# A change to a kernel

A Trainium2 kernel in Tile for eight cores. Each change is traced through the code before it is run; then its result is given, and at the end why.

## The inputs

From the reference program:

~~~python
kernel_name = 'mk_prb_d1_jaxref_r8_add70f'
~~~

The reference program's inputs, by name, type and shape, before any split over the cores:

~~~text
L0_attn_hidden_states: bfloat16 [4, 1024, 128]
L0_attn_W_q: bfloat16 [128, 128]
L0_attn_W_k: bfloat16 [128, 128]
L0_attn_W_v: bfloat16 [128, 128]
L0_attn_W_b: bfloat16 [128, 4]
L0_attn_conv_w_q: bfloat16 [128, 4]
L0_attn_conv_w_k: bfloat16 [128, 4]
L0_attn_conv_w_v: bfloat16 [128, 4]
L0_attn_fir_short_w: bfloat16 [4, 32, 3]
L0_attn_fir_long_w: bfloat16 [4, 32, 31]
L0_attn_W_fuse1: bfloat16 [512, 256]
L0_attn_b_fuse1: bfloat16 [256]
L0_attn_W_fuse2: bfloat16 [256, 16]
L0_attn_b_fuse2: bfloat16 [16]
L0_attn_others_log_tau: bfloat16 [4]
L0_attn_norm_w: bfloat16 [32]
L0_attn_W_o: bfloat16 [128, 128]
L0_ffn_Wgate: bfloat16 [128, 8]
L0_ffn_bgate: bfloat16 [8]
L0_ffn_W1: bfloat16 [8, 128, 256]
L0_ffn_b1: bfloat16 [8, 256]
L0_ffn_W2: bfloat16 [8, 128, 256]
L0_ffn_b2: bfloat16 [8, 256]
L0_ffn_Wg: bfloat16 [8, 256, 256]
L0_ffn_bg: bfloat16 [8, 256]
L0_ffn_Wl: bfloat16 [8, 256, 256]
L0_ffn_bl: bfloat16 [8, 256]
L0_ffn_W3: bfloat16 [8, 256, 128]
L0_ffn_b3: bfloat16 [8, 128]
~~~

## The kernel

This version passes the check below.

~~~python
import numpy as np
import ml_dtypes
import concourse.bass as bass
import concourse.tile as tile
from concourse import mybir
from concourse.libnrt import PhysicalAddress
from concourse.replica_groups import get_dma_mask_from_physical, logical_to_physical_core_id
BF = mybir.dt.bfloat16
F32 = mybir.dt.float32
ALU = mybir.AluOpType
AF = mybir.ActivationFunctionType
AX = mybir.AxisListType
POOL = mybir.EngineType.Pool
X = "L0_attn_hidden_states"
LEVELS = (2, 4, 8, 16, 32)
DIAG = 4096.0
HALO = 64
N = 512
def input_shard_spec():
    return {X: (("core_a", "core_b"), "hbm", None)}
def _consts():
    i = np.arange(128)
    r, c = i[:, None], i[None, :]
    blocks = {}
    blocks["ident"] = (r == c) * 1.0
    low = (r == c + 1) & (c % 2 == 0)
    blocks["m2l"] = low * 1.0 + (r == c) / DIAG
    blocks["m2u"] = low.T * 1.0 + (r == c) / DIAG
    blocks["dneg"] = (r == c) * -DIAG
    for b in LEVELS[:4]:
        same = (r // (2 * b)) == (c // (2 * b))
        blocks["mu%d" % b] = (same & ((r // b) % 2 == 0) & ((c // b) % 2 == 1)) * 1.0
    blocks["mA"] = (c >= r) * 1.0
    hb = (r // 32) == (c // 32)
    blocks["bo"] = hb * 1.0
    blocks["bo32"] = hb / 32.0
    blocks["rep"] = (r % 32 == c % 32) * 1.0
    blocks["ones"] = np.ones((128, 128))
    blocks["zero"] = np.zeros((128, 128))
    names = list(blocks)
    arr = np.concatenate([blocks[n] for n in names], axis=1).astype(ml_dtypes.bfloat16)
    return names, np.ascontiguousarray(arr)
def _route(arm, rank):
    me = int(arm) % 128
    base = arm.logical - arm.logical % 8
    phys = logical_to_physical_core_id(base + rank, arm.node_id_4)
    pa = PhysicalAddress.from_phys(phys, node_id=arm.node_id_4)
    return dict(pid=pa.pnc, routing_id=pa.rid, dma_engine_mask=get_dma_mask_from_physical(me, phys))
def kernel(tc, ins, outs):
    nc = tc.nc
    V, S, G, PE, SP = nc.vector, nc.scalar, nc.gpsimd, nc.tensor, nc.sync
    I = {k[3:]: v for k, v in ins.items()}
    x = ins[X]
    out = outs[0]
    names, arr = _consts()
    NCONST = arr.shape[1]
    cdram = nc.inline_tensor(arr, name="kconsts")
    from contextlib import ExitStack
    es = ExitStack()
    with es:
        cp = es.enter_context(tc.tile_pool(name="cp", bufs=1))
        wp = es.enter_context(tc.tile_pool(name="wp", bufs=2))
        psA = es.enter_context(tc.tile_pool(name="psA", bufs=4, space=bass.MemoryType.PSUM))
        psF = es.enter_context(tc.tile_pool(name="psF", bufs=3, space=bass.MemoryType.PSUM))
        psO = es.enter_context(tc.tile_pool(name="psO", bufs=1, space=bass.MemoryType.PSUM))
        dp = es.enter_context(tc.tile_pool(name="dp", bufs=1, space=bass.MemoryType.DRAM))
        def ct(name, shape, dt=BF):
            return cp.tile(shape, dt, name=name)
        def pa(dt=F32):
            return psA.tile([128, 512], dt, name="pa", tag="pa")
        def py_():
            return pa()[:, 0:256]
        def pf(dt=F32):
            return psF.tile([128, 512], dt, name="pf", tag="pf")
        x_h = ct("x_h", [HALO, 128])
        x_snd = ct("x_snd", [HALO, 128])
        recvS = ct("recvS", [128, 128])
        recv = ct("recv", [128, 8, 512])
        out_sb = ct("out_sb", [128, 4, 128])
        x_tm = ct("x_tm", [128, 4, 128])
        SP.dma_start(out=x_tm[:], in_=x[0].rearrange("(p t) d -> p t d", t=4))
        S.dma_start(out=x_snd[:], in_=x[0, 512 - HALO:512, :])
        ltau = ct("ltau", [128, 4])
        S.dma_start(out=ltau[:], in_=I["attn_others_log_tau"][:].partition_broadcast(128))
        wz = ct("wz", [128, 512])
        V.memset(wz[:].bitcast(F32), 0.0)
        G.memset(x_h[:].bitcast(F32), 0.0)
        G.memset(recvS[:].bitcast(F32), 0.0)
        G.memset(recv[:, 0:3].bitcast(F32), 0.0)
        V.memset(recv[:, 3:8].bitcast(F32), 0.0)
        ccm = es.enter_context(tc.collective(replica_groups=[list(range(8))], shared_outs=[x_h[:], recvS[:], recv[:]], sems=4))
        semH, semS, semO0, semO1 = ccm.sems
        S.preload_act_table_set("natural_log_exp_and_others")
        po = psO.tile([128, 512], F32, name="po", tag="po")
        for i in range(10):
            PE.matmul(po[:], lhsT=wz[:, 0:128], rhs=wz[:], start=True, stop=True)
        epsb = ct("epsb", [128, 4], F32)
        for i, v in enumerate((1e-5, 2e-6, 1e-6, 0.0)):
            V.memset(epsb[:, i:i + 1], v)
        def rsqrt(dst, src, ei, tmp):
            n = src.shape[0]
            S.activation(tmp, src, AF.Ln, bias=epsb[0:n, ei:ei + 1])
            return S.activation(dst, tmp, AF.Exp, scale=-0.5)
        cb = ct("cb", [128, NCONST])
        idt = ct("idt", [128, 128])
        SP.dma_start(out=idt[:], in_=cdram[:, 0:128])
        C = {n: cb[:, i * 128:(i + 1) * 128] for i, n in enumerate(names)}
        ident = idt[:]
        C["ident"] = ident
        wqkv = ct("wqkv", [128, 3, 128])
        cw = ct("cw", [128, 3, 512])
        ld = ((0, "attn_W_q", "attn_conv_w_q"), (1, "attn_W_k", "attn_conv_w_k"), (2, "attn_W_v", "attn_conv_w_v"))
        for i, w, c in (ld[1], ld[0], ld[2]):
            SP.dma_start(out=wqkv[:, i, :], in_=I[w][:, :])
            SP.dma_start(out=cw[:, i, :], in_=I[c][:, :].rearrange("c j -> (c j)").partition_broadcast(128))
            if i == 1:
                SP.dma_start(out=cb[:], in_=cdram[:, :])
        wb = ct("wb", [128, 4])
        SP.dma_start(out=wb[:], in_=I["attn_W_b"][:, :])
        wgate = ct("wgate", [128, 8])
        SP.dma_start(out=wgate[:], in_=I["ffn_Wgate"][:, :])
        bgate = ct("bgate", [128, 8])
        SP.dma_start(out=bgate[:], in_=I["ffn_bgate"][:].partition_broadcast(128))
        fsw = ct("fsw", [128, 3])
        flw = ct("flw", [128, 31])
        SP.dma_start(out=fsw[:], in_=I["attn_fir_short_w"][:, :, :].rearrange("h c j -> (h c) j"))
        SP.dma_start(out=flw[:], in_=I["attn_fir_long_w"][:, :, :].rearrange("h c j -> (h c) j"))
        W1 = ct("W1", [128, 8, 256])
        W2 = ct("W2", [128, 8, 256])
        Wg = ct("Wg", [128, 8, 2, 256])
        Wl = ct("Wl", [128, 8, 2, 256])
        W3 = ct("W3", [128, 8, 2, 128])
        b3 = ct("b3", [8, 128])
        wf1 = ct("wf1", [128, 4, 256])
        wf2 = ct("wf2", [128, 2, 16])
        bf2 = ct("bf2", [128, 16])
        nw = ct("nw", [128, 1])
        wo = ct("wo", [128, 128])
        brow = ct("brow", [66, 128])
        def load_ffn(lo, hi):
            SP.dma_start(out=W1[:, lo:hi], in_=I["ffn_W1"][lo:hi].rearrange("e h f -> h e f"))
            SP.dma_start(out=W2[:, lo:hi], in_=I["ffn_W2"][lo:hi].rearrange("e h f -> h e f"))
            for Wt, n in ((Wg, "Wg"), (Wl, "Wl"), (W3, "W3")):
                SP.dma_start(out=Wt[:, lo:hi].rearrange("h e k f -> h (e k) f"), in_=I["ffn_" + n][lo:hi].rearrange("e (k h) f -> h (e k) f", h=128))
        for i, n in enumerate(("b1", "b2", "bg", "bl")):
            SP.dma_start(out=brow[16 * i:16 * i + 16, :], in_=I["ffn_" + n][:, :].rearrange("e (k f) -> (e k) f", f=128))
        SP.dma_start(out=brow[64:66, :], in_=I["attn_b_fuse1"][:].rearrange("(k f) -> k f", f=128))
        load_ffn(0, 2)
        SP.dma_start(out=wf1[:], in_=I["attn_W_fuse1"][:, :].rearrange("(k p) f -> p k f", p=128))
        SP.dma_start(out=wf2[:], in_=I["attn_W_fuse2"][:, :].rearrange("(k p) f -> p k f", p=128))
        SP.dma_start(out=bf2[:], in_=I["attn_b_fuse2"][:].partition_broadcast(128))
        load_ffn(2, 5)
        for h in range(4):
            SP.dma_start(out=nw[32 * h:32 * h + 32, :], in_=I["attn_norm_w"][:].rearrange("(c o) -> c o", o=1))
        SP.dma_start(out=wo[:], in_=I["attn_W_o"][:, :])
        SP.dma_start(out=b3[:], in_=I["ffn_b3"][:, :])
        load_ffn(5, 8)
        for arm in tc.SwitchCoreId([POOL], n=128):
            rank = arm.logical % 8
            if rank % 2 == 0:
                ccm.remote_dma(x_h[:], x_snd[:], remote_sem=semH, **_route(arm, rank + 1))
            else:
                src = logical_to_physical_core_id(arm.logical - 1, arm.node_id_4)
                ne = bin(get_dma_mask_from_physical(src, int(arm) % 128)).count("1")
                ccm.wait_inc(semH, ne, acquire=[x_h[:]])
        hp = tc.high_priority(offset=1000000)
        hp.__enter__()
        st = ct("st", [128, 5, 6], F32)
        mv = ct("mv", [128, 5, 2], F32)
        rstd = ct("rstd", [128, 5], F32)
        for t in range(4):
            V.bn_stats(st[:, t], x_tm[:, t, :])
            V.bn_aggr(mv[:, t], st[:, t])
        lnv = ct("lnv", [128, 5], F32)
        lexp = rsqrt(rstd[:, 0:4], mv[:, 0:4, 1], 0, lnv[:, 0:4])
        xn = ct("xn", [128, 5, 128])
        for t in range(4):
            V.tensor_scalar(xn[:, t], x_tm[:, t, :], mv[:, t, 0:1], rstd[:, t:t + 1], ALU.subtract, ALU.mult)
        wf = ct("wf", [128, 3, 4, 128])
        for i in (1, 0, 2):
            G.tensor_mul(wf[:, i], wqkv[:, i, :].unsqueeze(1).to_broadcast([128, 4, 128]),
                         cw[:, i, :].rearrange("p (c j) -> p j c", j=4))
        xnT = ct("xnT", [128, HALO + N])
        xT = ct("xT", [128, N])
        px = pf(BF)
        for t in range(4):
            PE.transpose(px[:, t * 128:(t + 1) * 128], x_tm[:, t], ident)
        with tc.issue_after(lexp.ins):
            S.copy(xT[:].rearrange("d (p t) -> d t p", t=4), px[:].rearrange("d (t p) -> d t p", t=4))
        pn = pa(BF)
        for t in range(4):
            PE.transpose(pn[:, t * 128:(t + 1) * 128], xn[:, t], ident)
        xd = xnT[:, HALO:].rearrange("d (p t) -> d t p", t=4)
        V.tensor_copy(xd[:, 0:2], pn[:, 0:256].rearrange("d (t p) -> d t p", t=2))
        S.copy(xd[:, 2:4], pn[:, 256:512].rearrange("d (t p) -> d t p", t=2))
        for i in range(1):
            PE.matmul(po[:], lhsT=xn[:, 3], rhs=wz[:], start=True, stop=True)
        hst = V.bn_stats(st[0:HALO, 4], x_h[:])
        V.bn_aggr(mv[0:HALO, 4], st[0:HALO, 4])
        hexp = rsqrt(rstd[0:HALO, 4:5], mv[0:HALO, 4:5, 1], 0, lnv[0:HALO, 4:5])
        itau = ct("itau", [128, 4], F32)
        with tc.issue_after(hexp.ins):
            iexp = S.activation(itau[:], ltau[:], AF.Exp, scale=-1.0)
        with tc.issue_after(iexp.ins):
            spre = S.preload_act_table_set("silu_and_others")
        V.tensor_scalar(xn[0:HALO, 4], x_h[:], mv[0:HALO, 4, 0:1], rstd[0:HALO, 4:5], ALU.subtract, ALU.mult)
        xo = xnT[:, HALO:]
        kT = ct("kT", [128, N])
        qT = ct("qT", [128, N])
        VW = 32 + N + 4
        vT = ct("vT", [128, VW])
        def proj_main(i, mk):
            p = mk()
            for j in (3, 2, 1, 0):
                PE.matmul(p[:, 3 - j:], lhsT=wf[:, i, j], rhs=xnT[:, HALO:HALO - 3 + j + N], start=(j == 3), stop=False, skip_group_check=True)
            return p
        def proj_tail(i, p, dst):
            for j in (2, 1, 0):
                PE.matmul(p[:, 0:3 - j], lhsT=wf[:, i, j], rhs=xnT[:, HALO - 3 + j:HALO], start=False, stop=(j == 0), skip_group_check=True)
            return S.activation(dst, p[:], AF.Silu)
        pk = proj_main(1, pa)
        ph = pa(BF)
        PE.transpose(ph[:, 0:HALO], xn[0:HALO, 4], ident[0:HALO, 0:HALO])
        hcp = V.tensor_copy(xnT[:, 0:HALO], ph[:, 0:HALO])
        pq = proj_main(0, pa)
        proj_tail(1, pk, kT[:])
        proj_tail(0, pq, qT[:])
        PE.matmul(po[:], lhsT=C["zero"], rhs=xo, start=True, stop=False, skip_group_check=True)
        def tok(ap, t):
            return ap.rearrange("c (p t) -> c t p", t=4)[:, t, :]
        with tc.issue_after(hcp.ins):
            ftap = ct("ftap", [128, 34])
            V.tensor_copy(ftap[:, 0:31], flw[:])
            V.tensor_copy(ftap[:, 31:34], fsw[:])
            wcol = ct("wcol", [128, 4, 9])
            V.memset(wcol[:], 0.0)
            p = pa()
            ftm = ct("ftm", [128, 4, 34])
            V.tensor_mul(ftm[:], ftap[:].unsqueeze(1).to_broadcast([128, 4, 34]),
                         C["bo"].rearrange("p (h c) -> p h c", c=32)[:, :, 0:1].to_broadcast([128, 4, 34]))
            PE.matmul(p[:, 0:136], lhsT=C["rep"], rhs=ftm[:].rearrange("p h j -> p (h j)"), start=True, stop=True)
            pw = p[:, 0:136].rearrange("p (h j) -> p h j", h=4)
            for k in range(4):
                ks = slice(32 * k, 32 * k + 32)
                n = 8 if k < 3 else 7
                V.tensor_copy(wcol[ks, :, 0:n], pw[ks, :, k:k + 4 * n - 3:4])
                if k < 3:
                    V.tensor_copy(wcol[ks, :, 8:9], pw[ks, :, 31 + k:32 + k])
            wfir = ct("wfir", [128, 36, 32])
            G.tensor_mul(wfir[:], C["rep"][:, 0:32].unsqueeze(1).to_broadcast([128, 36, 32]),
                         wcol[:].rearrange("p h g -> p (h g)").unsqueeze(2).to_broadcast([128, 36, 32]))
        with tc.issue_after(hcp.ins):
            p = pf()
            for t in range(4):
                PE.matmul(p[:, t * 8:(t + 1) * 8], lhsT=tok(xT[:], t), rhs=wgate[:], start=True, stop=True)
            p2 = pf()
            PE.matmul(p2[:, 0:8], lhsT=C["ones"], rhs=wgate[:], start=True, stop=True)
            csg = ct("csg", [128, 8], F32)
            V.tensor_copy(csg[:], p2[:, 0:8])
            bgf = ct("bgf", [128, 8], F32)
            V.tensor_copy(bgf[:], bgate[:])
            gt = ct("gt", [128, 4, 8], F32)
            V.tensor_mul(gt[:], csg[:].unsqueeze(1).to_broadcast([128, 4, 8]), mv[:, 0:4, 0:1].to_broadcast([128, 4, 8]))
            V.tensor_tensor(gt[:], p[:, 0:32].rearrange("p (t e) -> p t e", t=4), gt[:], ALU.subtract)
        def halves(ap, b, which):
            return ap.rearrange("p t (n two b) -> p t n two b", two=2, b=b)[:, :, :, which, :]
        Uo = ct("Uo", [128, 4, 4, 4, 128])
        Yb = ct("Yb", [128, 5, 4, 4, 128])
        def zero_half(ap, b, which):
            f = ap.rearrange("p h t j -> p (h t) j").bitcast(F32)
            return G.memset(halves(f, b // 2, which), 0.0)
        zer = []
        for li, b in enumerate(LEVELS):
            if li < 4:
                zer.append(zero_half(Uo[:, li], b, 0))
                zer.append(zero_half(Yb[:, li], b, 1))
            else:
                zer.append(G.memset(Yb[:, li].bitcast(F32), 0.0))
        for z in zer:
            tc.add_manual_dep(z.ins, hst.ins.name, mybir.DependencyInfo(mybir.DependencyClass.Sync, mybir.DependencyReason.DATA))
        sqk = ct("sqk", [128, N])
        sqq = ct("sqq", [128, N])
        kp = ct("kp", [128, N])
        qn = ct("qn", [128, N])
        I32 = mybir.dt.int32
        def newton(dst, ms, w, nm):
            ni = ct(nm + "i", [128, w], I32)
            ny = ct(nm + "y", [128, w], I32)
            na = ct(nm + "a", [128, w], F32)
            nb = ct(nm + "b", [128, w], F32)
            V.tensor_single_scalar(ni[:], ms.bitcast(I32), 1, ALU.logical_shift_right)
            V.tensor_scalar(ny[:], ni[:], -1.0, 1597463007.0, ALU.mult, ALU.add)
            yc = ny[:].bitcast(F32)
            for k in range(2):
                V.tensor_mul(na[:], yc, yc)
                V.scalar_tensor_tensor(nb[:], na[:], -0.5, ms, ALU.mult, ALU.mult)
                V.scalar_tensor_tensor(dst if k == 1 else yc, nb[:], 1.5, yc, ALU.add, ALU.mult)
        boc = C["bo"].rearrange("p (h c) -> p h c", c=32)[:, :, 0]
        ms = ct("ms", [128, 48], F32)
        th = ct("thb", [128, 16], F32)
        ib = ct("ib", [128, 16], F32)
        pb = pa()
        for t in range(4):
            PE.matmul(pb[:, 4 * t:4 * t + 4], lhsT=xo[:, 128 * t:128 * t + 128], rhs=wb[:], start=True, stop=True)
        with tc.issue_after(spre.ins):
            S.activation(th[:], pb[:, 0:16], AF.Tanh, scale=0.5)
        V.tensor_scalar(th[:], th[:], 0.5, 0.5, ALU.mult, ALU.add)
        V.tensor_scalar(ms[:, 32:48], th[:], 1e-18, None, ALU.max)
        V.reciprocal(ib[:], ms[:, 32:48])
        V.tensor_mul(sqk[:], kT[:], kT[:])
        V.tensor_mul(sqq[:], qT[:], qT[:])
        V.memset(vT[:, 32 + N:], 0.0)
        pv0 = proj_main(2, pf)
        vsilu = proj_tail(2, pv0, vT[:, 32:32 + N])
        p = pf()
        for j in range(4):
            PE.matmul(p[:, 0:32], lhsT=wf[:, 2, j], rhs=xnT[:, HALO - 35 + j:HALO - 3 + j], start=(j == 0), stop=(j == 3))
        with tc.issue_after(vsilu.ins):
            vsilu = S.activation(vT[:, 0:32], p[:, 0:32], AF.Silu)
        ptk = pa(BF)
        for t in range(4):
            PE.transpose(ptk[:, t * 128:(t + 1) * 128], kT[:, t * 128:(t + 1) * 128], ident)
        pss = pa()
        for t in range(4):
            PE.matmul(pss[:, 4 * t:4 * t + 4], lhsT=sqk[:, 128 * t:128 * t + 128], rhs=boc, start=True, stop=True)
        for t in range(4):
            PE.matmul(pss[:, 16 + 4 * t:16 + 4 * t + 4], lhsT=sqq[:, 128 * t:128 * t + 128], rhs=boc, start=True, stop=True)
        bT = ct("bT", [128, 66], F32)
        p = pf(BF)
        PE.transpose(p[:, 0:66], brow[:], ident[0:66, 0:66])
        V.tensor_copy(bT[:], p[:, 0:66])
        hp.__exit__(None, None, None)
        V4 = ct("V4", [128, 4, VW - 4])
        pw_ = pa()
        for i in range(5):
            PE.matmul(pw_[:], lhsT=vT[:, 32:160], rhs=qT[:], start=True, stop=True)
        pe4 = pf()
        for h in range(4):
            hs = slice(32 * h, 32 * h + 32)
            p = pf()
            for k in range(4):
                ks = slice(32 * k, 32 * k + 32)
                PE.matmul(p[ks, :], lhsT=ident[hs, hs], rhs=vT[hs, k:k + 512], start=True, stop=True, tile_position=(32 * h, 32 * k))
            S.copy(V4[:, h, 0:512], p[:])
        for h in range(4):
            for k in range(4):
                ks = slice(32 * k, 32 * k + 32)
                PE.matmul(pe4[ks, 32 * h:32 * h + 32], lhsT=ident[:, 32 * h:32 * h + 32], rhs=vT[:, 512 + k:544 + k], start=True, stop=True, tile_position=(0, 32 * k))
        S.copy(V4[:, :, 512:544], pe4[:, 0:128].rearrange("p (h u) -> p h u", h=4))
        fl = ct("fl", [128, N])
        fs = ct("fs", [128, N])
        for dst, gs in ((fs, (8,)), (fl, tuple(range(8)))):
            p = pf()
            for g in gs:
                u = 30 if g == 8 else 2 + 4 * g
                for h in range(4):
                    PE.matmul(p[32 * h:32 * h + 32, :], lhsT=wfir[:, 9 * h + g], rhs=V4[:, h, u:u + N], start=(g == gs[0]), stop=(g == gs[-1]), tile_position=(0, 32 * h), skip_group_check=True)
            S.copy(dst[:], p[:])
        hp = tc.high_priority(offset=1000000)
        hp.__enter__()
        i2 = names.index("m2l")
        pm = {}
        def dneg(h):
            pm[h] = pa()
            PE.matmul(pm[h][:], lhsT=C["dneg"], rhs=ident.unsqueeze(1).to_broadcast([128, 4, 128]), start=True, stop=False, skip_group_check=True)
        V.scalar_tensor_tensor(ms[:, 0:16], pss[:, 0:16], 1e-6, ib[:], ALU.add, ALU.mult)
        V.tensor_scalar(ms[:, 16:32], pss[:, 16:32], 1e-6, None, ALU.add)
        rr = ct("rr", [128, 48])
        newton(rr[:], ms[:], 48, "n1")
        dneg(0)
        dneg(1)
        Kt = ct("Kt", [128, 4, 128])
        B = ct("B", [128, 4, 4, 64])
        V.tensor_mul(Kt[:].rearrange("p t (h d) -> p t h d", h=4), ptk[:].rearrange("p (t h d) -> p t h d", t=4, h=4)[:, 0:4],
                     rr[:, 0:16].rearrange("p (t h) -> p t h", h=4).unsqueeze(3).to_broadcast([128, 4, 4, 32]))
        p = pa(BF)
        for t in range(4):
            PE.transpose(p[:, t * 128:(t + 1) * 128], Kt[:, t], ident)
        kcp = V.tensor_copy(kp[:, 0:256], p[:, 0:256])
        S.copy(kp[:, 256:512], p[:, 256:512])
        rqx = ct("rqx", [128, 16, 32])
        G.tensor_copy(rqx[:], rr[:, 16:32].unsqueeze(2).to_broadcast([128, 16, 32]))
        G.tensor_copy(B[:, :, :, 32:64], Kt[:].rearrange("p t (h d) -> p t h d", h=4))
        sbt = ct("sbt", [128, 16])
        V.tensor_mul(sbt[:], th[:], rr[:, 32:48])
        with tc.issue_after(kcp.ins):
            V.tensor_mul(gt[:], gt[:], rstd[:, 0:4].unsqueeze(2).to_broadcast([128, 4, 8]))
            V.tensor_add(gt[:], gt[:], bgf[:].unsqueeze(1).to_broadcast([128, 4, 8]))
            m8 = ct("m8", [128, 4, 8], F32)
            for t in range(4):
                V.max(m8[:, t], gt[:, t])
            dd = ct("dd", [128, 4], F32)
            V.tensor_tensor(dd[:], m8[:, :, 0], m8[:, :, 1], ALU.subtract)
            with tc.issue_after(spre.ins):
                S.activation(dd[:], dd[:], AF.Tanh, scale=0.5)
            w2 = ct("w2", [128, 4], F32)
            V.tensor_scalar(w2[:], dd[:], -0.5, 0.5, ALU.mult, ALU.add)
            g1 = ct("g1", [128, 4, 8], F32)
            g2 = ct("g2", [128, 4, 8], F32)
            V.tensor_tensor(g1[:], gt[:], m8[:, :, 0:1].to_broadcast([128, 4, 8]), ALU.is_ge)
            V.tensor_tensor(g2[:], gt[:], m8[:, :, 1:2].to_broadcast([128, 4, 8]), ALU.is_ge)
            V.tensor_mul(g1[:], g1[:], dd[:].unsqueeze(2).to_broadcast([128, 4, 8]))
            V.tensor_mul(g2[:], g2[:], w2[:].unsqueeze(2).to_broadcast([128, 4, 8]))
            comb = ct("comb", [128, 4, 8])
            V.tensor_add(comb[:], g1[:], g2[:])
        TTT = ct("TTT", [128, 4, 1024])
        def Tv(h, w):
            return TTT[:, h, 512 * w:512 * w + 512].rearrange("p (t j) -> p t j", t=4)
        nM = ct("nM", [128, 4, 4, 128])
        AT = ct("AT", [128, 4, 4, 128])
        def bct(ap):
            return ap.unsqueeze(1).to_broadcast([128, 4, ap.shape[-1]])
        def mask_half(ap, b, which):
            m = ap.rearrange("p (n two b) -> p n two b", two=2, b=b)[:, :, which, :]
            return m.unsqueeze(1).to_broadcast([128, 4, 128 // (2 * b), b])
        m2lu = cb[:, i2 * 128:(i2 + 2) * 128]
        for g in range(2):
            for h in (2 * g, 2 * g + 1):
                if h not in pm:
                    dneg(h)
            for t in range(4):
                ts = slice(128 * t, 128 * t + 128)
                for h in (2 * g, 2 * g + 1):
                    hs = slice(32 * h, 32 * h + 32)
                    PE.matmul(pm[h][:, ts], lhsT=kp[hs, ts], rhs=kp[hs, ts], start=False, stop=True, skip_group_check=True)
            for h in (2 * g, 2 * g + 1):
                S.activation(nM[:, h].rearrange("p t j -> p (t j)"), pm[h][:], AF.Copy, scale=-1.0)
                V.tensor_mul(TTT[:, h, 0:1024].rearrange("p (w t j) -> p w t j", w=2, t=4),
                             nM[:, h].unsqueeze(1).to_broadcast([128, 2, 4, 128]),
                             m2lu.rearrange("p (w j) -> p w j", w=2).unsqueeze(2).to_broadcast([128, 2, 4, 128]))
                V.tensor_mul(halves(Uo[:, 0, h], 2, 1), halves(nM[:, h], 2, 1), mask_half(C["mu2"], 2, 1))
        for li, b in enumerate(LEVELS[:4]):
            if li >= 1:
                for h in range(4):
                    G.tensor_mul(halves(Uo[:, li, h], b, 1), halves(nM[:, h], b, 1), mask_half(C["mu%d" % b], b, 1))
        p = pf(BF)
        for t in range(4):
            PE.transpose(p[:, t * 128:(t + 1) * 128], vT[:, 32 + t * 128:32 + (t + 1) * 128], ident)
        with tc.issue_after(kcp.ins):
            V.tensor_mul(B[:, :, :, 0:32], p[:].rearrange("p (t h d) -> p t h d", t=4, h=4)[:, 0:4],
                         sbt[:].rearrange("p (t h) -> p t h", h=4).unsqueeze(3).to_broadcast([128, 4, 4, 32]))
        p = pf()
        for t in range(4):
            PE.matmul(p[:, t * 128:(t + 1) * 128], lhsT=rqx[:, 4 * t:4 * t + 4].rearrange("p h c -> p (h c)"), rhs=ident, start=True, stop=True)
        with tc.issue_after(kcp.ins):
            V.tensor_mul(qn[:], qT[:], p[:])
        combT = ct("combT", [8, N])
        p = pf(BF)
        for t in range(4):
            PE.transpose(p[0:8, t * 128:(t + 1) * 128], comb[:, t], ident)
        S.copy(combT[:].rearrange("e (p t) -> e t p", t=4), p[0:8, :].rearrange("e (t p) -> e t p", t=4))
        cdr = dp.tile([8, N], BF, name="cdr")
        SP.dma_start(out=cdr[:, :], in_=combT[:])
        cbc = ct("cbc", [128, 8, N])
        SP.dma_start(out=cbc[:], in_=cdr[:, :].partition_broadcast(128))
        hp.__exit__(None, None, None)
        def bias(i, e, f):
            c = 16 * i + 2 * e + f
            return bT[:, c:c + 1]
        zz = {}
        ss = {}
        def pick(late):
            return pa() if late else pf()
        def ffn_x(e, late=False):
            z = wp.tile([128, 2, N], BF, name="z", bufs=4)
            zz[e] = z
            for f in range(2):
                fsl = slice(f * 128, (f + 1) * 128)
                p1 = pick(late)
                PE.matmul(p1[:], lhsT=W1[:, e, fsl], rhs=xo, start=True, stop=True)
                x1 = wp.tile([128, N], BF, name="x1", bufs=3)
                S.activation(x1[:], p1[:], AF.Identity, bias=bias(0, e, f))
                p2 = pick(late)
                PE.matmul(p2[:], lhsT=W2[:, e, fsl], rhs=xo, start=True, stop=True)
                if e >= EZ or f == 1:
                    x2 = wp.tile([128, N], BF, name="x2", bufs=3)
                    S.activation(x2[:], p2[:], AF.Identity, bias=bias(1, e, f))
                    (V if e >= EZ else G).tensor_mul(z[:, f], x1[:], x2[:])
                else:
                    V.scalar_tensor_tensor(z[:, f], p2[:], bias(1, e, f), x1[:], ALU.add, ALU.mult)
        def ffn_g(e, after, late=False):
            z = zz[e]
            for f in range(2):
                fsl = slice(f * 128, (f + 1) * 128)
                p1 = pf()
                for k in range(2):
                    PE.matmul(p1[:], lhsT=Wg[:, e, k, fsl], rhs=z[:, k], start=(k == 0), stop=(k == 1))
                sg = wp.tile([128, N], BF, name="sg")
                with tc.issue_after(after.ins):
                    act = S.activation(sg[:], p1[:], AF.Silu, bias=bias(2, e, f))
                sc = wp.tile([128, N], BF, name="sc", bufs=4)
                (V if e == 7 else G).tensor_mul(sc[:], sg[:], cbc[:, e])
                ss[e, f] = sc
            return act
        def ffn_l(e, late=False):
            z = zz[e]
            oo = wp.tile([128, 2, N], BF, name="oo")
            for f in range(2):
                fsl = slice(f * 128, (f + 1) * 128)
                p2 = pick(late)
                for k in range(2):
                    PE.matmul(p2[:], lhsT=Wl[:, e, k, fsl], rhs=z[:, k], start=(k == 0), stop=(k == 1))
                if e >= 2 and f == 0:
                    lb = wp.tile([128, N], BF, name="lb")
                    S.activation(lb[:], p2[:], AF.Identity, bias=bias(3, e, f))
                    V.tensor_mul(oo[:, f], lb[:], ss[e, f][:])
                else:
                    V.scalar_tensor_tensor(oo[:, f], p2[:], bias(3, e, f), ss[e, f][:], ALU.add, ALU.mult)
            if e == 7:
                zz["oo"] = oo
                return
            for t in range(4):
                for f in range(2):
                    PE.matmul(po[:, t * 128:(t + 1) * 128], lhsT=tok(oo[:, f], t), rhs=W3[:, e, f], start=False, stop=False, skip_group_check=True)
        EA, EB, EZ = 4, 5, 3
        ffn_x(0)
        for t in range(4):
            PE.matmul(po[:, t * 128:(t + 1) * 128], lhsT=tok(combT[:], t), rhs=b3[:], start=False, stop=False, skip_group_check=True)
        for h in range(4):
            hs = slice(32 * h, 32 * h + 32)
            p = pf()
            for t in range(4):
                ts = slice(128 * t, 128 * t + 128)
                PE.matmul(p[:, ts], lhsT=kp[hs, ts], rhs=qn[hs, ts], start=True, stop=True)
            ATr = wp.tile([128, N], BF, name="ATr", bufs=4)
            S.copy(ATr[:], p[:])
            G.tensor_mul(AT[:, h], ATr[:].rearrange("p (t j) -> p t j", t=4), bct(C["mA"]))
        ffn_x(1)
        for e in range(EA):
            last_silu = ffn_g(e, spre)
            ffn_x(e + 2)
            ffn_l(e)
        hp = tc.high_priority(offset=1000000)
        hp.__enter__()
        def two(ap, b, which):
            return ap.rearrange("p (n two b) -> p n two b", two=2, b=b)[:, :, which, :]
        def mg_y(li, h):
            b = LEVELS[li]
            py = py_()
            yv = py.rearrange("p (t n b) -> p t n b", t=4, b=b)
            for t in range(4):
                PE.matmul(yv[:, t], lhsT=Uo[:, li, h, t] if b < 32 else nM[:, h, t], rhs=two(Tv(h, 0)[:, t], b, 0), start=True, stop=True)
            if b < 32:
                S.copy(halves(Yb[:, li, h], b, 0), yv)
            else:
                S.copy(Yb[32:64, li, h, :, 0:32], yv[32:64, :, 0])
                S.copy(Yb[96:128, li, h, :, 64:96], yv[96:128, :, 1])
        def mg_z(li, h):
            b = LEVELS[li]
            last = b == 32
            Y = Yb[:, li, h]
            pz = pa()
            pv = pz[:].rearrange("p (w t n b) -> p w t n b", w=2, t=4, b=b)
            for t in range(4):
                if not last:
                    PE.matmul(pv[:, 0, t], lhsT=Tv(h, 1)[:, t], rhs=two(Y[:, t], b, 0), start=True, stop=True)
                PE.matmul(pv[:, 1, t], lhsT=Y[:, t], rhs=two(Tv(h, 1)[:, t], b, 1), start=True, stop=True)
            V.tensor_add(halves(Tv(h, 1), b, 1), halves(Tv(h, 1), b, 1), pv[:, 1])
            if not last:
                V.tensor_add(halves(Tv(h, 0), b, 0), halves(Tv(h, 0), b, 0), pv[:, 0])
        units = [(li, h) for li in range(5) for h in range(4)]
        mg_y(*units[0])
        for i in range(len(units)):
            if i + 1 < len(units):
                mg_y(*units[i + 1])
            mg_z(*units[i])
        Ysb = ct("Ysb", [64, 4, 4, 64])
        Ud = ct("Ud", [128, 4, 128])
        Wn = ct("Wn", [128, 4, 128])
        def uw_y(h):
            py = py_()
            pv = py.rearrange("p (t d) -> p t d", t=4)
            for t in range(4):
                PE.matmul(pv[0:64, t], lhsT=Tv(h, 1)[0:64, t, 0:64], rhs=B[0:64, t, h], start=True, stop=True)
            S.copy(Ysb[:, h], pv[0:64])
        def uw_z(h):
            pz = pa()
            zv = pz[:, 0:256].rearrange("p (t d) -> p t d", t=4)
            for t in range(4):
                PE.matmul(zv[64:128, t], lhsT=nM[0:64, h, t, 64:128], rhs=Ysb[:, h, t], start=True, stop=True, tile_position=(0, 64))
            V.tensor_add(B[64:128, :, h], B[64:128, :, h], zv[64:128])
        def uw_u(h):
            hs = slice(32 * h, 32 * h + 32)
            pu = pa()
            uv = pu[:, 0:256].rearrange("p (t d) -> p t d", t=4)
            for t in range(4):
                PE.matmul(uv[:, t], lhsT=Tv(h, 1)[:, t], rhs=B[:, t, h], start=True, stop=True)
            V.tensor_copy(Ud[:, :, hs], uv[:, :, 0:32])
            S.activation(Wn[:, :, hs], uv[:, :, 32:64], AF.Copy, scale=-1.0)
        uw_y(0)
        for h in range(4):
            if h + 1 < 4:
                uw_y(h + 1)
            uw_z(h)
            if h:
                uw_u(h - 1)
        uw_u(3)
        Gt = ct("Gt", [128, 4, 128])
        Nt = ct("Nt", [128, 4, 128])
        p = pa()
        for t in range(4):
            PE.matmul(p[:, t * 128:(t + 1) * 128], lhsT=Wn[:, t], rhs=Kt[:, t], start=True, stop=False)
            PE.matmul(p[:, t * 128:(t + 1) * 128], lhsT=ident, rhs=ident, start=False, stop=True)
        V.tensor_mul(Gt[:], p[:].rearrange("p (t j) -> p t j", t=4), bct(C["bo"]))
        p = pa()
        for t in range(4):
            PE.matmul(p[:, t * 128:(t + 1) * 128], lhsT=Kt[:, t], rhs=Ud[:, t], start=True, stop=True)
        V.tensor_mul(Nt[:], p[:].rearrange("p (t j) -> p t j", t=4), bct(C["bo"]))
        qt = ct("qt", [128, N])
        p = pa()
        for t in range(4):
            for h in range(4):
                PE.matmul(p[32 * h:32 * h + 32, t * 128:(t + 1) * 128], lhsT=Wn[:, t, 32 * h:32 * h + 32], rhs=AT[:, h, t], start=True, stop=True, tile_position=(0, 32 * h))
        V.tensor_add(qt[:], qn[:], p[:])
        pd = pa()
        PE.matmul(pd[:], lhsT=C["zero"], rhs=qn[:], start=True, stop=False, skip_group_check=True)
        for t in range(4):
            ts = slice(128 * t, 128 * t + 128)
            for h in range(4):
                PE.matmul(pd[32 * h:32 * h + 32, ts], lhsT=Ud[:, t, 32 * h:32 * h + 32], rhs=AT[:, h, t], start=False, stop=False, tile_position=(0, 32 * h), skip_group_check=True)
        SPt = [None]
        xs = ct("SP1", [128, 256])
        p = pa()
        PE.matmul(p[:, 0:128], lhsT=Gt[:, 0], rhs=ident, start=True, stop=True)
        S.copy(xs[:, 128:256], p[:, 0:128])
        V.tensor_copy(xs[:, 0:128], Nt[:, 0])
        SPt.append(xs)
        for t in range(1, 4):
            w = 256 if t < 3 else 128
            xs2 = ct("SP%d" % (t + 1), [128, 256])
            p = pa()
            PE.matmul(p[:, 0:w], lhsT=Gt[:, t], rhs=SPt[t][:, 0:w], start=True, stop=True)
            V.tensor_add(xs2[:, 0:128], p[:, 0:128], Nt[:, t])
            if t < 3:
                S.copy(xs2[:, 128:256], p[:, 128:256])
            SPt.append(xs2)
        Send = SPt[4][:, 0:128]
        for arm in tc.SwitchCoreId([POOL], n=128):
            rank = arm.logical % 8
            if rank % 2 == 0:
                r = _route(arm, rank + 1)
                ccm.remote_dma(recvS[:], Send, remote_sem=semS, **r)
            else:
                src = logical_to_physical_core_id(arm.logical - 1, arm.node_id_4)
                ne = bin(get_dma_mask_from_physical(src, int(arm) % 128)).count("1")
                ccm.wait_inc(semS, ne, acquire=[recvS[:]])
        qp = ct("qp", [128, N])
        V.tensor_copy(qp[:, 0:128], qt[:, 0:128])
        p = pa()
        for t in range(1, 4):
            PE.matmul(p[:, t * 128:(t + 1) * 128], lhsT=SPt[t][:, 128:256], rhs=qt[:, t * 128:(t + 1) * 128], start=True, stop=True)
        S.copy(qp[:, 128:512], p[:, 128:512])
        for t in range(1, 4):
            ts = slice(128 * t, 128 * t + 128)
            PE.matmul(pd[:, ts], lhsT=SPt[t][:, 0:128], rhs=qt[:, ts], start=False, stop=False, skip_group_check=True)
        PE.matmul(pd[:], lhsT=recvS[:], rhs=qp[:], start=False, stop=True, skip_group_check=True)
        dT = ct("dT", [128, N])
        S.activation(dT[:], pd[:], AF.Copy)
        hid = B[:].rearrange("p (f t) h d -> p f (t h d)", f=2)
        for f in range(2):
            p = pa()
            for k, r in enumerate((xo, fs[:], fl[:], dT[:])):
                PE.matmul(p[:], lhsT=wf1[:, k, f * 128:(f + 1) * 128], rhs=r, start=(k == 0), stop=(k == 3))
            with tc.issue_after(last_silu.ins):
                gel = S.activation(hid[:, f], p[:], AF.Gelu, bias=bT[:, 64 + f:65 + f])
        p = pa()
        for t in range(4):
            for f in range(2):
                PE.matmul(p[:, t * 16:(t + 1) * 16], lhsT=hid[:, f, t * 128:(t + 1) * 128], rhs=wf2[:, f], start=(f == 0), stop=(f == 1))
        lg = ct("lg", [128, 4, 4, 4], F32)
        V.tensor_add(lg[:].rearrange("p t h j -> p t (h j)"), p[:, 0:64].rearrange("p (t c) -> p t c", t=4), bct(bf2[:]))
        zt = ct("zt", [128, 16, 4], F32)
        lgv = lg[:].rearrange("p t h j -> p (t h) j")
        V.tensor_mul(zt[:, :, 0:3].rearrange("p (t h) j -> p t h j", t=4), lg[:, :, :, 0:3],
                     itau[:].unsqueeze(1).unsqueeze(3).to_broadcast([128, 4, 4, 3]))
        mx = ct("mx", [128, 16], F32)
        V.tensor_reduce(mx[:], zt[:, :, 0:3], axis=AX.X, op=ALU.max)
        V.tensor_tensor(zt[:, :, 0:3], zt[:, :, 0:3], mx[:].unsqueeze(2).to_broadcast([128, 16, 3]), ALU.subtract)
        V.tensor_copy(zt[:, :, 3:4], lgv[:, :, 3:4])
        th = ct("tg", [128, 16, 4], F32)
        S.activation(th[:], zt[:], AF.Tanh, scale=0.5)
        den = ct("den", [128, 16, 3], F32)
        ex = ct("ex", [128, 16, 3], F32)
        V.tensor_scalar(den[:], th[:, :, 0:3], -1.0, 1.0, ALU.mult, ALU.add)
        V.reciprocal(den[:], den[:])
        V.scalar_tensor_tensor(ex[:], th[:, :, 0:3], 1.0, den[:], ALU.add, ALU.mult)
        sm = ct("sm", [128, 16], F32)
        V.tensor_reduce(sm[:], ex[:], axis=AX.X, op=ALU.add)
        pr = ct("pr", [128, 16], F32)
        V.tensor_scalar(pr[:], th[:, :, 3], 0.5, 0.5, ALU.mult, ALU.add)
        pv_ = ct("pv_", [128, 16], F32)
        V.tensor_scalar(pv_[:], pr[:], 0.09, 0.9, ALU.mult, ALU.add)
        V.tensor_mul(pv_[:], pv_[:], pr[:])
        wgt = ct("wgt", [128, 16], F32)
        V.tensor_scalar(wgt[:], pv_[:], -1.0, 1.0, ALU.mult, ALU.add)
        V.reciprocal(sm[:], sm[:])
        V.tensor_mul(wgt[:], wgt[:], sm[:])
        pp = ct("pp", [128, 16, 4])
        V.tensor_mul(pp[:, :, 0:3], ex[:], wgt[:].unsqueeze(2).to_broadcast([128, 16, 3]))
        V.tensor_copy(pp[:, :, 3], pv_[:])
        ppr = TTT[:, 0:2].rearrange("p a (j t h c) -> p (a j) t h c", j=2, t=4, h=4)
        for j in range(4):
            (V if j % 2 else G).tensor_copy(ppr[:, j].rearrange("p t h c -> p (t h) c"), pp[:, :, j].unsqueeze(2).to_broadcast([128, 16, 32]))
        acc = nM[:].rearrange("p h t j -> p h (t j)")
        for j, src in enumerate((fs[:], fl[:], dT[:], vT[:, 32:32 + N])):
            p = pa()
            for t in range(4):
                PE.matmul(p[:, t * 128:(t + 1) * 128], lhsT=ppr[:, j, t].rearrange("p h c -> p (h c)"), rhs=ident, start=True, stop=True)
            V.tensor_mul(acc[:, j], src, p[:])
        o = ct("o", [128, N])
        osum = pa()
        for j in range(4):
            PE.matmul(osum[:], lhsT=ident, rhs=acc[:, j], start=(j == 0), stop=(j == 3))
        osq = ct("osq", [128, N])
        S.activation(osq[:], osum[:], AF.Square)
        S.copy(o[:], osum[:])
        p = pa()
        for t in range(4):
            PE.matmul(p[:, 4 * t:4 * t + 4], lhsT=osq[:, t * 128:(t + 1) * 128], rhs=C["bo32"].rearrange("p (h c) -> p h c", c=32)[:, :, 0], start=True, stop=True)
        ms = ct("ms2", [128, 16], F32)
        V.tensor_scalar(ms[:], p[:, 0:16], 1e-5, None, ALU.add)
        rms = ct("rms", [128, 16])
        newton(rms[:], ms[:], 16, "n2")
        rmsr = ct("rmsr", [128, 16, 32])
        V.tensor_copy(rmsr[:], rms[:].unsqueeze(2).to_broadcast([128, 16, 32]))
        orn = pa()
        for t in range(4):
            PE.matmul(orn[:, t * 128:(t + 1) * 128], lhsT=rmsr[:, 4 * t:4 * t + 4].rearrange("p h c -> p (h c)"), rhs=ident, start=True, stop=True)
        on = ct("on", [128, N])
        V.tensor_mul(on[:], o[:], orn[:])
        hp.__exit__(None, None, None)
        nwf = ct("nwf", [128, 1], F32)
        V.tensor_copy(nwf[:], nw[:])
        won = ct("won", [128, 128])
        V.tensor_scalar(won[:], wo[:], nwf[:], None, ALU.mult)
        if EA + 2 < 8:
            ffn_x(EA + 2)
        for e in range(EA, 8):
            ffn_g(e, gel)
            if e + 3 < 8:
                ffn_x(e + 3, e >= EB)
            ffn_l(e, e >= EB)
        outv = out_sb[:].rearrange("p t d -> p (t d)")
        xv = x_tm[:].rearrange("p t d -> p (t d)")
        for t in range(4):
            PE.matmul(po[:, t * 128:(t + 1) * 128], lhsT=tok(on[:], t), rhs=won[:], start=False, stop=False, skip_group_check=True)
        last = zz["oo"]
        for hf in range(2):
            cs = slice(256 * hf, 256 * hf + 256)
            for t in (2 * hf, 2 * hf + 1):
                for f in range(2):
                    PE.matmul(po[:, t * 128:(t + 1) * 128], lhsT=tok(last[:, f], t), rhs=W3[:, 7, f], start=False, stop=(f == 1), skip_group_check=True)
            V.tensor_add(outv[:, cs], xv[:, cs], po[:, cs])
        of = out[:, :, :].rearrange("b s d -> (b s) d").rearrange("(r p t) d -> p r (t d)", r=8, t=4)
        for hf, sem in ((0, semO0), (1, semO1)):
            cs = slice(256 * hf, 256 * hf + 256)
            for arm in tc.SwitchCoreId([POOL], n=128):
                rank = arm.logical % 8
                if rank:
                    ccm.remote_dma(recv[:, rank, cs], outv[:, cs], remote_sem=sem, **_route(arm, 0))
                else:
                    tot = 0
                    for r in range(1, 8):
                        src = logical_to_physical_core_id(arm.logical + r, arm.node_id_4)
                        tot += bin(get_dma_mask_from_physical(src, int(arm) % 128)).count("1")
                    ccm.wait_inc(sem, tot, acquire=[recv[:, :, cs]])
        for hf in range(2):
            cs = slice(256 * hf, 256 * hf + 256)
            SP.dma_start(out=of[:, 0, cs], in_=outv[:, cs])
        for hf in range(2):
            cs = slice(256 * hf, 256 * hf + 256)
            SP.dma_start(out=of[:, 1:8, cs], in_=recv[:, 1:8, cs])
~~~

## The check

Each version is built for the chip and then run in the instruction-level simulator with its race detector on. The run must end, and the outputs must be finite and agree with the reference within bounds. A version can fail by a data race, a semaphore race, a deadlock, NaN or inf, wrong values, a read of memory that it has not written, or a refusal by the build. The simulator fills memory that was never written with NaN and refuses most reads of bytes that still belong to an earlier tile. Tile gives a tile its slot at its first write; tiles of one tag take their slots in the order in which the code first writes them, while other ready work may be reordered; a deadlock over slots is found when the kernel is built.

## Change 1, to the kernel above

~~~diff
--- before.py
+++ after.py
@@ -60,18 +60,24 @@
     with es:
         cp = es.enter_context(tc.tile_pool(name="cp", bufs=1))
         wp = es.enter_context(tc.tile_pool(name="wp", bufs=2))
-        psA = es.enter_context(tc.tile_pool(name="psA", bufs=4, space=bass.MemoryType.PSUM))
-        psF = es.enter_context(tc.tile_pool(name="psF", bufs=3, space=bass.MemoryType.PSUM))
+        psA = es.enter_context(tc.tile_pool(name="psA", bufs=1, space=bass.MemoryType.PSUM))
+        psF = es.enter_context(tc.tile_pool(name="psF", bufs=1, space=bass.MemoryType.PSUM))
         psO = es.enter_context(tc.tile_pool(name="psO", bufs=1, space=bass.MemoryType.PSUM))
         dp = es.enter_context(tc.tile_pool(name="dp", bufs=1, space=bass.MemoryType.DRAM))
         def ct(name, shape, dt=BF):
             return cp.tile(shape, dt, name=name)
+        rot = {"pa": 0, "pf": 0}
+        def bank(pool, nm, n, dt):
+            i = rot[nm]
+            rot[nm] = i + 1
+            w = 512
+            return pool.tile([128, w], dt, name="%s%d" % (nm, i), offset=2048 * (i % n))
         def pa(dt=F32):
-            return psA.tile([128, 512], dt, name="pa", tag="pa")
+            return bank(psA, "pa", 4, dt)
         def py_():
             return pa()[:, 0:256]
         def pf(dt=F32):
-            return psF.tile([128, 512], dt, name="pf", tag="pf")
+            return bank(psF, "pf", 3, dt)
         x_h = ct("x_h", [HALO, 128])
         x_snd = ct("x_snd", [HALO, 128])
         recvS = ct("recvS", [128, 128])
~~~

### Trace

1. The hunks, in order.
   - `psA` goes from `bufs=4` to `bufs=1`, and `psF` from `bufs=3` to `bufs=1`. `psO` is unchanged.
   - `rot` and `bank()` are new. Each call gets a fresh name (`pa0`, `pa1`, ..., `pf0`, ...) and an explicit `offset=2048 * (i % n)`.
   - `pa()` now takes bank i mod 4, and `pf()` takes bank i mod 3. The shapes stay `[128, 512]`. The shared tags "pa" and "pf" are gone.
   - No semaphore, DMA or operand is edited.

2. Space. The offsets of `pa` are 0, 2048, 4096 and 6144, so four banks. The offsets of `pf` are 0, 2048 and 4096, so three banks. With `po` that makes 8 banks of 2 KiB, which is the 16 KiB per partition that the Trainium skill's PSUM page gives. An F32 tile fills 2048 bytes and a BF tile 1024, so neither crosses a bank. The names are unique. How the builder sizes a pool from offsets is not in the printed lines. If it takes the extent, the total fits.

3. What changes in placement. Before, tile i of tag "pa" took any free slot of four. Now it must have bank i mod 4, so it needs tile i-4 released, even if another bank is idle. A release depends on all accessors of the tile, including those written later in the code. The question is whether any tile lives across four later calls of its own kind (three for `pf`) while its last accessor needs the last of those calls.

4. Early `pa` calls: `pn` 0, `pk` 1, `ph` 2, `pq` 3, the `ftm` product 4, `pb` 5, `ptk` 6, `pss` 7, `pw_` 8.
   - Tile 4 needs `pn` copied out to `xd`: fine.
   - `pb` (bank 1) needs `pk` read by the k Silu. That Silu follows `proj_tail(1, pk, kT[:])`, which needs `ph` (bank 2) and `hcp`, and none of these needs `pb`.
   - `ptk` (bank 2) needs `hcp`. `pss` (bank 3) needs the q Silu. `pw_` (bank 0) needs the `wcol` copies. All are free of a cycle.

5. `dneg(0)` is 9 (bank 1), after the Tanh reads `pb`. `dneg(1)` is 10 (bank 2) and needs `ptk` released. The reader of `ptk` is `V.tensor_mul(Kt[:]...)`, written after `dneg(1)`. Does that close a loop? `Kt` needs `rr`, which needs `pss` and `ib`, and not `pm[1]`. The vector work can go ahead of the waiting matmul, so this closes with a possible stall. The `Kt` transpose is 11 (bank 3, after `pss`). `dneg(2)` is 12 (bank 0, after `pw_`, which has no reader). `dneg(3)` is 13 (bank 1) and needs only `pm[0]` read into `nM[:, 0]`.

6. Merge units. `mg_y(*units[0])` is 14 (bank 2). Trip i=0 makes y1 15 and z0 16. Trip i=10 makes y11 35 and z10 36. Trip i=18 makes y19 51 and z18 52. The last trip, i=19, makes only z19, which is 53. That is 20 + 20 = 40 tiles, 14 to 53. Tile y(i+1) is read by its copy into `Yb` at once, and four calls later its bank is asked for again with nothing pending on the newcomer. No cycle.

7. The `uw` stage has 4 y, 4 z and 4 u tiles, 54 to 65, all short-lived. Then `Gt`'s p is 66, `Nt`'s p is 67, `qt`'s p is 68, and `pd` is 69, bank 69 mod 4 = 1.

8. After `pd`, the state chain:
   - `p` for `Gt[:, 0]` is 70, bank 2.
   - t=1 is 71, bank 3.
   - t=2 is 72, bank 0.
   - t=3 is 73, bank 1, the bank of `pd`.

   Is `pd` done by then? Its first writes are the zero matmul and the `Ud`/`AT` products with `stop=False`. Still to come are `PE.matmul(pd[:, ts], lhsT=SPt[t][:, 0:128], ...)`, `PE.matmul(pd[:], lhsT=recvS[:], rhs=qp[:], ...)` and the only reader, `S.activation(dT[:], pd[:], AF.Copy)`. So `pd` is live.

9. Does the end of `pd` need tile 73? The `recvS` matmul follows the second `SwitchCoreId` block, whose odd arm has `acquire=[recvS[:]]` and whose even arm sends `Send`. `Send = SPt[4][:, 0:128]`, and `SPt[4]` is `xs2` of trip t=3, written by `V.tensor_add(xs2[:, 0:128], p[:, 0:128], Nt[:, t])` from tile 73. The chain is: 73 written → `SP4` → exchange block → `recvS` matmul → `dT` → release of `pd` → bank 1 free → 73 written. This is a closed cycle.

10. Could reordering break it? Every link is a data or slot dependency, so no order of ready work helps. In the passing version `pd` held one of four slots and tiles 70 to 73 rotated through the other three, since 70 is free once `SP1` is filled. The fixed modulo takes that away.

11. Could the builder place 73 over the live `pd` instead? Then `start=True` on 73 would overwrite the partial sums and the later `pd` accesses would touch bytes of another tile. That also fails, but the stated release rule waits for every accessor, so the wait is the expected form.

12. `pf`: `px` 0, gate 1, `p2` 2, `pv0` 3, halo 4, `bT` 5, `pe4` 6 (bank 0), then the h loop 7, 8, 9, 10. Tile 9 shares bank 0 with `pe4`. `pe4` is first written after the loop, and a slot is given at first write, so `pe4` waits for h=2's `S.copy` and then runs. `fs` 11 and `fl` 12 follow: 12 (bank 0) waits for the `pe4` copy, which comes before it. No cycle, and the `ffn` tiles are each consumed locally.

13. Late `pa`: `osum`, its square-sum `p` and `orn` span three calls, and `osum` is read by `osq` and `o` without needing a fourth. The late `ffn` tiles are short. Only `pd` spans four calls.

14. Weighing. The space fits, and the `ptk` and `pe4` suspicions close. The `pd` bank cycle holds on every schedule and is a cycle over slots, which is found when the kernel is built. The residual doubt is how an explicit offset over a live tile is treated, which would move the failure to another class. The forecast is a deadlock over the bank of `pd` at tile `pa73`.

Verdict before the run: it deadlocks (chance of passing: 4 in 100).

### Result

The version deadlocked.

~~~text
concourse.bass_interp.DeadlockException: Deadlock detected!
Tile pa73_1467 (needed by I-1468, InstMatmult from kernel.py::638) is waiting for a slot of tag 'offset=2048 bytes=2048 bufs=1 align_bytes=32' of pool 'psA' (bufs=1); all of that tag's slots are held by pa69_1433.
Tile pf67_1770 (needed by I-1771, InstMatmult from kernel.py::480) is waiting for a slot of tag 'offset=2048 bytes=2048 bufs=1 align_bytes=32' of pool 'psF' (bufs=1); all of that tag's slots are held by pf64_1751.
Tile pf68_1775 (needed by I-1776, InstMatmult from kernel.py::476) is waiting for a slot of tag 'offset=4096 bytes=2048 bufs=1 align_bytes=32' of pool 'psF' (bufs=1); all of that tag's slots are held by pf65_1758.
Tile pf72_1803 (needed by I-1804, InstMatmult from kernel.py::493) is waiting for a slot of tag 'offset=0 bytes=2048 bufs=1 align_bytes=32' of pool 'psF' (bufs=1); all of that tag's slots are held by pf69_1779.
If the tiles on a line above must be live at the same time, raise bufs= for their tag or give some of them another tag.
If tiles on the same bytes must be live at the same time, give one of them other bytes, for example with offset= or a larger ring window.
Core 0, ins I-1469, InstTensorTensor from kernel.py::639 deadlocked waiting for instruction I-1468, InstMatmult from kernel.py::638 to complete in instruction I-1469
Core 0, ins I-1470, BassTileSwitchBlock from kernel.py::644 deadlocked waiting for instruction I-1469, InstTensorTensor from kernel.py::639 to complete in instruction I-1470
Core 0, ins I-1609, InstMatmult from kernel.py::662 deadlocked waiting for instruction I-1564, InstRemoteWaitInc from kernel.py::652 to complete in instruction I-1609
Core 0, ins I-1609, InstMatmult from kernel.py::662 deadlocked waiting for instruction I-1520, InstRemoteWaitInc from kernel.py::652 to complete in instruction I-1609
Core 0, ins I-1609, InstMatmult from kernels/tile_own_68040277ad
~~~

## Trying a fix

Steps 8 and 9 found this fault: the message's `pa73`, trip t=3 of the state chain, waits at offset 2048 for `pa69`, which is `pd`. The `pf` lines trail it through `gel`. A repair can let that trip pass over `pd`'s bank; stepping `rot["pa"]` there does so.

~~~diff
--- before.py
+++ after.py
@@ -634,4 +634,6 @@
         for t in range(1, 4):
             w = 256 if t < 3 else 128
+            if t == 3:
+                rot["pa"] += 1
             xs2 = ct("SP%d" % (t + 1), [128, 256])
             p = pa()
~~~

Trip t=3 becomes tile 74 on bank 2, free once `SP1` is filled. The `qp` product is 75 on bank 3, and the two `hid` products are 76 and 77. Tile 77 is the next on `pd`'s bank, and `dT` does not need it. Later tiles shift by one bank but `osum` still spans only three calls. Space stays at eight banks. The remaining risk is a second fault in the late part, hidden so far; it looks small. Chance of passing: 90 in 100.

The patched version passed the check.

The pass confirms that once trip t=3 passes over bank 1, nothing else in the build or the simulated run fails, including the late part. The patched version was not run on a chip. The patch cures the fault for the check. It gives up the strict i mod 4 rotation at one point, and the skip is tied by hand to where `pd` falls in the count. The code shows no second place that needs it. The try's "`osum` still spans only three calls" overstates its life: `osq` and `o` read `osum` before the next `pa()` call, so it spans no later one.

## Why change 1 failed

The deciding rule has two parts. The stated check says that a slot is given at first write, and a slot is freed only after every access of its tile, those written later in the code included. With fixed offsets, a tile must therefore not ask for the bank of an accumulator whose remaining accesses depend on that tile.

In the passing kernel, four interchangeable slots protected these lines: `pd` kept one and the chain rotated through the other three.

On a chip. The build stops while the instructions are being ordered, so no program exists and nothing reaches a chip.

The trace in hindsight. The forecast of the deadlock was right, for the right cause; steps 8 and 9 decided it.

Step 13's "Only `pd` spans four calls" is false if taken over all the `pa` tiles. `ptk` is tile 6, and tiles 7, 8, 9 and 10 are requested before `V.tensor_mul(Kt[:]...)` reads it. That span is harmless because `Kt` does not need tile 10, as step 5 had worked out.

Step 10's "Every link is a data or slot dependency" is false for one link. The odd arm's `ccm.wait_inc` does not read `Send`; it is held because the switch block is scheduled as one unit. The message shows this: the block I-1470 waits for the `V.tensor_add` I-1469, and the `recvS` matmul I-1609 waits for the `wait_inc` instructions of line 652. The cycle still holds in every order.

The result settles step 11's doubt: the builder waits for a live tile at the same offset and does not overwrite it. It also settles step 2's doubt whether the pools fit, since the patched version passed with the same pools.

To carry over. When a rotating tag is replaced by fixed offsets taken modulo n, list each tile still accessed after n later requests and test whether its remaining accesses depend on the tile that returns to its bank. Long-lived accumulators such as `pd` come first.
